# A change to a kernel

A Trainium2 kernel in raw Bass. Each change is traced through the code before it is run; then its result is given, and at the end why.

## The inputs

From the reference program:

~~~python
kernel_name = 'mk_gnn_ffn_d1_gnn_r64_75e456'
~~~

The reference program's inputs, by name, type and shape:

~~~text
x: float32 [10000, 1024]
src: int32 [5000]
dst: int32 [5000]
L0_gnn_rms_w: float32 [1024]
L0_gnn_W_down: float32 [1024, 256]
L0_gnn_Wl: float32 [256, 256]
L0_gnn_Wr: float32 [256, 256]
L0_gnn_att: float32 [4, 64]
L0_gnn_W_up: float32 [256, 1024]
L0_ffn_expert_tokens: float32 [8, 1024]
L0_ffn_W1: float32 [8, 1024, 64]
L0_ffn_b1: float32 [8, 64]
L0_ffn_W2: float32 [8, 64, 64]
L0_ffn_b2: float32 [8, 64]
L0_ffn_W3: float32 [8, 64, 1024]
L0_ffn_b3: float32 [8, 1024]
~~~

## The kernel

This version passes the check below. Parts that the changes do not touch are left out, as marked.

~~~python
from contextlib import ExitStack
import concourse.bass as bass
from concourse import mybir
N, D = 10000, 1024
E = 5000
HID, H = 256, 4
HD = HID // H
NE, EH = 8, 64
P, J = 125, 4
G = P * J
NG = N // G
KD = D // 128
KH = HID // 128
MF = NE * EH // 128
HALF = 512
# ... lines 16 to 19 left out
CB = 4
# ... lines 21 to 27 left out
HV = HID + H
FAR = -1.0e38
PAIRS = NE * NE
CAP = 10240
TT = 256
# ... lines 33 to 39 stand in the diff
SENT = 520
F32, F32R, BF16, I32 = mybir.dt.float32, mybir.dt.float32r, mybir.dt.bfloat16, mybir.dt.int32
ALU = mybir.AluOpType
ACT = mybir.ActivationFunctionType
AX = mybir.AxisListType
def wait(engine, sem, value):
    if isinstance(value, int) and value <= 0:
        return
    engine.wait_ge(sem, value)
def build(nc, x, src, dst, rms_w, w_down, wl, wr, att, w_up, tok, w1, b1, w2, b2, w3, b3, out):
    ctx = ExitStack()
    with ctx:
# ... lines 52 to 54 left out
        def run_of(at, *items):
            made = []
            for name, shape, dt in items:
                made.append(put(name, shape, dt, at))
                size = 2 if dt == BF16 else 4
                for n in shape[1:]:
                    size *= n
                at += (size + 31) // 32 * 32
            return (*made, at)
        def sem(name):
            return ctx.enter_context(nc.semaphore(name))
        psum = ctx.enter_context(nc.psum_tensor("psum", [128, 8 * HALF], F32))
        bank = [psum[:, HALF * i:HALF * (i + 1)] for i in range(8)]
        table = nc.dram_tensor("node_table", [TABLE, 2 * HID], F32)
        where_from = nc.dram_tensor("where_from", [N, 1], I32)
        rows_x1 = nc.dram_tensor("rows_x1", [N, ROW], F32)
        lists = nc.dram_tensor("lists", [(PAIRS + 1) * CAP, 1], I32)
        (att_bc, stat, mv, var, rstd, nbias, tok_st, tok_c, s0, sig, neg_half, pos_half, rmsw, tie, pair_mask,
         tri, not_before, ones, base, bcap, summing, m2_hi, m2_lo, from_idx, tok_id, score, rank, sel, slot,
         t_col, dup_mask, dup_rest, scat_idx, row_of_edge, idx_now, row_now, atb) = run_of(
# ... lines 75 to 77 left out
            ("tok_st", [128, KD, 128], F32R), ("tok_c", [128, KD, NE], F32), ("s0", [P, NG, J, NE], F32),
            ("sig", [P, NG, J], F32), ("neg_half", [P, J], F32), ("pos_half", [P, J], F32), ("rmsw", [128, KD], F32),
# ... lines 80 to 87 left out
        (dst_col, dst_next_col, src_idx, dst_idx, trash, last_of_chunk, eq_last, earlier,
         pe_pair, pexp, flags, through, chunk_flags, at0) = run_of(
            atb,
            ("dst_col", [P + 1, NC], F32), ("dst_next_col", [P, NC], F32), ("src_idx", [P, NC], I32),
            ("dst_idx", [P, NC], I32), ("trash", [P, 1], F32),
            ("last_of_chunk", [NC, 1], F32), ("eq_last", [P, NC], F32), ("earlier", [NC, NC], F32),
            ("pe_pair", [P, 2, H, NC], F32), ("pexp", [P, 2, H, NC], F32), ("flags", [2 * NC, 2, P], F32),
            ("through", [2 * NC, 2, P], F32), ("chunk_flags", [2 * NC, 2, H], F32))
        (beats, ties, onehot, steps, slot_f, edges_end) = run_of(
# ... lines 97 to 107 stand in the diff
            at0,
            ("ident", [128, 128], F32), ("b3_hl", [128, D], F32R), ("sel_t", [128, NE, NE], F32),
            ("b1p", [128, NE, NE], F32), ("b2p", [128, NE, NE], F32), ("b_raw", [128, 2, NE], F32),
            ("tile_tab", [1, 4, NT], I32))
        wup_hi, wup_lo, w1_tab, at2 = run_of(
            at1,
            ("wup_hi", [128, KH, D], F32R), ("wup_lo", [128, KH, D], F32R),
            ("w1_tab", [128, NE, 2, KD, EH], F32R))
        wup_raw = put("wup_raw", [128, KH, D], F32, at1 + KH * D * 4)
        w1_raw = put("w1_raw", [128, NE, 2, KD, EH], F32, at1 + 2 * KH * D * 4)
        xt_hi, xt_lo, _ = run_of(at1, ("xt_hi", [128, KD, TT], F32R), ("xt_lo", [128, KD, TT], F32R))
        w2_tab, at3 = run_of(at2, ("w2_tab", [128, SLOTS, 2 * EH], F32R))
        w2_raw = put("w2_raw", [128, SLOTS, 2 * EH], F32, at2)
        (ax, axn, axt_hi, axt_lo, ht_hi, ht_lo, trow, wd_hi, wd_lo, wlr_hi, wlr_lo, a_end) = run_of(
            at2,
            ("ax", [P, 2, J * D], F32), ("axn", [P, 2, J, D], F32),
# ... lines 124 to 126 left out
            ("wd_hi", [128, KD, HID], F32R), ("wd_lo", [128, KD, HID], F32R),
            ("wlr_hi", [128, KH, 2 * HID], F32R), ("wlr_lo", [128, KH, 2 * HID], F32R))
        wd_raw = put("wd_raw", [128, KD, HID], F32, a_end - 2 * KH * 2 * HID * 4 - KD * HID * 4)
        wlr_raw = put("wlr_raw", [128, KH, 2 * HID], F32, a_end - KH * 2 * HID * 4)
        (idx_rows, idx_f, tok_rows, b3_raw, b3_hi, b3_lo, own_rows, sc_t, sentinel, before_raw, ones_raw,
         rest_raw, bcap_i, p_i, setup_end) = run_of(
            at1,
            ("idx_rows", [2 * NC, 3, P + 1], I32), ("idx_f", [2 * NC, 3, P + 1], F32), ("tok_rows", [NE, D], F32),
            ("b3_raw", [2 * NE, D], F32), ("b3_hi", [2 * NE, D], F32R), ("b3_lo", [2 * NE, D], F32),
# ... lines 136 to 139 left out
        xls, xld, dst_row, at4 = run_of(
            at2, ("xls", [P + 1, NC, HV], F32), ("xld", [P, NC, HID], F32), ("dst_row", [P + 1, E], I32))
        td, msg, at5 = run_of(
            at4, ("td", [P, TD, CG, 2 * HID], F32), ("msg", [P, 2, 2, CG, HID], F32))
        zmat, _ = run_of(at5, ("zmat", [P, NC, NC], F32))
        wup_t, b_end = run_of(at5, ("wup_t", [128, KD, HID], F32))
        max_t, seg, tips, tip_row, carried, carried_t, _ = run_of(
            at4, ("max_t", [2 * NC, 2, P], F32), ("seg", [2 * NC, 2, 2, P], F32), ("tips", [2 * NC, 2, 2], F32),
            ("tip_row", [H, 3, 2 * NC], F32), ("carried", [H, 2, 2 * NC + 1], F32), ("carried_t", [2 * NC, 2, H], F32))
        (smat, tot, rden, lsb, carry, sums_end) = run_of(
            at4,
            ("smat", [P + 1, NC - 2 * CB, P], F32), ("tot", [P, CB, H], F32),
            ("rden", [P, CB, H], F32), ("lsb", [NC, HV], F32), ("carry", [NC, HV], F32))
        (cx1, cx2, agg, aggt_hi, aggt_lo, c_end) = run_of(
            at3,
            ("cx1", [P, J, ROW], F32), ("cx2", [P, J, ROW], F32), ("agg", [P, 2, J, HID], F32),
# ... lines 156 to 165 stand in the diff
        assert origin + max(a_end, b_end, r_end) <= nc.sbuf_usable_end, (a_end, b_end, r_end, nc.sbuf_usable_end - origin)
        consts = sem("consts")
        raw_idx, raw_small, raw_wa, raw_wlr, raw_wc = (
            sem("raw_idx"), sem("raw_small"), sem("raw_wa"), sem("raw_wlr"), sem("raw_wc"))
# ... lines 170 to 195 left out
        x1_put = [sem(f"x1_put{b}") for b in range(3)]
# ... lines 197 to 199 left out
        c_atp, c_ahi, c_alo, c_scm, c_up, c_upv = (
            sem("c_atp"), sem("c_ahi"), sem("c_alo"), sem("c_scm"), sem("c_up"), sem("c_upv"))
# ... lines 202 to 207 left out
        idx_loaded = [sem(f"idx_loaded{b}") for b in range(2)]
        r_clear, far_zero = sem("r_clear"), sem("far_zero")
        rows_in = [sem(f"rows_in{b}") for b in range(NR)]
        rows_out = [sem(f"rows_out{b}") for b in range(NR)]
# ... lines 212 to 220 stand in the diff
        t_g = table[0:N, :].rearrange("(g p j) d -> g p (j d)", p=P, j=J)
        t_half = table[:, :].rearrange("n (a d) -> (n a) d", a=2)
        t_edge = t_half[2 * N:2 * N + E, :].rearrange("(p c) d -> p c d", p=P)
        T_A, S_A, H_A, X_A = bank[0:3], bank[3], bank[4:6], bank[6:8]
# ... lines 225 to 227 left out
        T_R, H1, H2, Y = bank[0:2], bank[2], bank[3], bank[4:8]
        ranks = RK[0:P, 0:J * PAIRS].rearrange("p (j b) -> p j b", j=J)
        x1_g = rows_x1[:, :].rearrange("(g p j) d -> g p (j d)", p=P, j=J)
        def rows_of(t):
            return (t + NX // 2) % NX
        def w2_part(t, a):
            return st_w2[EH * a:EH * (a + 1), t % 2, :, EH * a:EH * (a + 1)]
# ... lines 235 to 238 left out
        WP0, WPIECES = 4, 2 * KH + KD
        def weight_piece(n):
            if n < 2 * KH:
                k, cols = n // 2, slice(HALF * (n % 2), HALF * (n % 2 + 1))
# ... lines 243 to 264 left out
        def _(sp):
# ... lines 266 to 270 left out
            for j in range(J):
                for rows in (slice(0, SPLIT), slice(SPLIT, P)):
                    sp.dma_start(ax[rows, 0, D * j:D * (j + 1)], x_g[0, rows, D * j:D * (j + 1)]
# ... lines 274 to 313 left out
            for k in range(KD):
# ... lines 315 to 320 left out
            def load_cx(g):
                for rows in (slice(0, SPLIT), slice(SPLIT, P)):
                    sp.dma_start(cx[g % 3][rows, :, 0:D],
                                 x_g[g, rows, :].rearrange("p (j d) -> p j d", j=J)).then_inc(cx_loaded[g % 3], 16)
# ... lines 325 to 327 left out
            def store_rows(b, par):
                sp.wait_ge(b_out, b + 1)
                for rows in (slice(0, SPLIT), slice(SPLIT, P)):
                    sp.dma_start(t_edge[rows, bass.ds(CB * b, CB), :], xld[rows, bass.ds(CB * b, CB), :]
# ... lines 332 to 339 left out
            def store_x1(g):
# ... lines 341 to 344 left out
                for rows in (slice(0, SPLIT), slice(SPLIT, P)):
                    sp.dma_start(x1_g[g, rows, :], cx[b][rows, :, :].rearrange("p j d -> p (j d)")
                                 ).then_inc(x1_put[b], 16)
            for g in range(NG):
                if 1 <= g and g + 2 < NG:
                    sp.wait_ge(x1_put[(g - 1) % 3], 32 * ((g - 1) // 3 + 1))
# ... lines 351 to 356 left out
            def load_list(t):
                off = sp.value_load(tile_tab[0:1, 0, t:t + 1], min_val=0, max_val=(PAIRS + 1) * CAP - TT)
                if t >= NI:
                    sp.wait_ge(rows_out[(t - NI) % NR], 32 * ((t - NI) // NR + 1))
                wait(sp, idx_loaded[t % 2], 16 * (t // 2))
                sp.dma_start(idx_in[:, t % NI, :],
                             lists[bass.ds(off, TT), :].rearrange("(p s) a -> p (s a)", s=NS)
                             ).then_inc(idx_loaded[t % 2], 16)
            def upper_w2(t):
                slot = sp.value_load(tile_tab[0:1, 2, t:t + 1], min_val=0, max_val=SLOTS - 1)
                wait(sp, r_h2, t - 1)
                wait(sp, w2_up, 16 * t)
                sp.dma_start(w2_part(t, 1).bitcast(F32),
                             w2_tab[EH:2 * EH, bass.ds(slot, 1), :].rearrange("p a (v k) -> p (a v) k", v=2).bitcast(F32)
                             ).then_inc(w2_up, 16)
            def load_w3(t):
# ... lines 373 to 379 stand in the diff
            sp.wait_ge(r_tab, 1)
            for par in range(2):
                sp.wait_ge(list_put[par], 16 * J * (NG // 2))
            for t in range(AHEAD):
                load_list(t)
            for b in range(3):
                sp.wait_ge(x1_put[b], 32 * ((NG - b + 2) // 3))
            load_w3(0)
            load_w3(1)
            sp.wait_ge(w2_lo, 1)
            sp.wait_ge(cleared, 2)
            upper_w2(0)
            load_w3(2)
            load_list(AHEAD)
            load_list(AHEAD + 1)
# ... lines 395 to 402 stand in the diff
                sp.wait_ge(rows_out[b], 32 * ((NT - b + NR - 1) // NR))
        @block.gpsimd
        def _(pool):
            pool.memset(idx_rows[:, :, :], -1)
            pool.memset(tok_st[:, :, :].bitcast(F32), 0.0)
            pool.memset(ident[:, :], 0.0).then_inc(consts, 1)
            pool.wait_ge(consts, 1)
            pool.affine_select(out=ident[:, :], in_=ident[:, :], compare_op=ALU.not_equal, fill=1.0, base=0,
# ... lines 411 to 500 left out
            def rstd_c(g):
                pool.wait_ge(c_var, g + 1)
                pool.tensor_tensor(cx[g % 3][:, :, D], var[:, g % 2, :], neg_half[:, :], ALU.pow
# ... lines 504 to 512 left out
            def lower_w2_table():
                pool.wait_ge(w2_hi, 1)
                pool.tensor_tensor(w2_tab[:, :, EH:2 * EH], w2_raw[:, :, EH:2 * EH], w2_tab[:, :, 0:EH].bitcast(F32),
                                   ALU.subtract).then_inc(w2_lo, 1)
# ... lines 517 to 532 left out
            def clear_rows(t):
                pool.memset(xb[:, rows_of(t), :, D:D + 2], 0.0).then_inc(r_clear, 1)
            def take_rows(t):
                b = t % NR
                if t >= NX:
                    pool.wait_ge(rows_out[(t - NX) % NR], 32 * ((t - NX) // NR + 1))
                wait(pool, rows_in[b], 32 * (t // NR))
                pool.wait_ge(idx_loaded[t % 2], 16 * (t // 2 + 1))
                if t < NX:
                    pool.wait_ge(far_zero, t + 1)
                else:
                    pool.wait_ge(r_clear, t - NX + 1)
                for s in range(NS):
                    pool.indirect_dma_start(
# ... lines 547 to 556 stand in the diff
                if t + NX < NT:
                    clear_rows(t + NX)
                wait(pool, rows_out[b], 32 * (t // NR))
                for s in range(NS):
                    pool.indirect_dma_start(
                        out=out[:, :],
                        out_offset=bass.IndirectOffsetOnAxis(ap=idx_in[:, t % NI, s:s + 1], axis=0),
                        in_=xb[:, rows_of(t), s, 0:D], in_offset=None, bounds_check=N - 1, oob_is_err=False
                    ).then_inc(rows_out[b], 16)
            for b in range(3):
# ... lines 567 to 580 stand in the diff
        @block.scalar
        def _(act):
            def norm(g, par, j):
                act.wait_ge(a_nb, g + 1)
                wait(act, a_tp, KD * (g - 1))
                act.activation(axn[:, par, j, :], ax[:, par, D * j:D * (j + 1)], ACT.Identity,
                               bias=nbias[:, par, j:j + 1], scale=rstd[:, par, j:j + 1]).then_inc(a_xn, 1)
            def high(g, k):
                t = KD * g + k
                act.wait_ge(a_tp, t + 1)
                wait(act, a_mm, t - 3)
                act.activation(axt_hi[:, k % 4, :], T_A[BANK_A[k]][:, 0:G], ACT.Copy).then_inc(a_hi, 1)
            def body(g, par):
                norms = {5: (0,), 6: (1,), 7: (2, 3)} if isinstance(g, int) and g == 0 else {j + 2: (j,) for j in range(J)}
                for k in range(2, KD):
# ... lines 596 to 601 left out
                for m in range(KH):
                    act.wait_ge(a_mm, KD * (g + 1))
                    wait(act, a_lr, J * (g - 1))
                    act.activation(ht_hi[:, par, m, :], H_A[m][:, 0:G], ACT.Copy).then_inc(a_hhi, 1)
                act.wait_ge(a_sc, g + 1)
                wait(act, a_sct, g)
                act.activation(sc_t[:, :], S_A[:, 0:G], ACT.Copy).then_inc(a_scp, 1)
# ... lines 609 to 615 left out
            def empty_lr(g, par, j):
                act.wait_ge(a_lr, J * g + j + 1)
                wait(act, t_stored[par], 16 * (g - par))
                act.activation(trow[:, par, 2 * HID * j:2 * HID * (j + 1)], X_A[0][0:P, :],
                               ACT.Copy).then_inc(a_ev_s, 1)
# ... lines 621 to 626 left out
            tok_t = X_A[1][:, 0:KD * NE].rearrange("p (k e) -> p k e", e=NE)
            act.activation(tok_c[:, :, :], tok_t, ACT.Copy)
            act.activation(tok_st[:, :, 0:NE], tok_t, ACT.Copy).then_inc(tok_split, 1)
# ... lines 630 to 634 left out
            act.activation(wlr_hi[:, :, :], wlr_raw[:, :, :], ACT.Copy).then_inc(wlr_split, 1)
            pairs(act, body, 2)
            store_table(NG - 2, 0)
            for half in range(2):
# ... lines 639 to 642 left out
                for rows in (slice(0, SPLIT), slice(SPLIT, P)):
                    act.dma_start(t_g[NG - 1, rows, columns], trow[rows, 1, columns]).then_inc(t_stored[1], 16)
            def split_piece(b):
                if b == WP0:
                    act.wait_ge(raw_wc, 16 * (1 + KD))
                hi, _, raw = weight_piece(b - WP0)
                act.activation(hi, raw, ACT.Copy).then_inc(b_split_s, 1)
            def body_b(b, t):
                if 0 <= b - WP0 < WPIECES:
                    split_piece(b)
                if b == WP0:
                    for n in range(4):
                        act.wait_ge(wupt_tp, n + 1)
                        act.activation(wup_t[:, 2 * n:2 * n + 2, :].rearrange("p k h -> p (k h)"), bank[4 + n], ACT.Copy
                                       ).then_inc(wupt_cp, 1)
                wait_gathered(act, b, t)
                act.activation(xld[:, bass.ds(CG * b, CG), :], td[:, t, :, 0:HID], ACT.Copy).then_inc(b_xld, 1)
                act.wait_ge(b_sum, b + 1)
                wait(act, b_red, 2 * (b - 1))
                act.activation(msg[:, t % 2, :, :, :], messages(t % 2), ACT.Copy, scale=SLOPE).then_inc(b_slope, 1)
# ... lines 663 to 666 left out
            with act.Fori(0, NB) as b:
                for q in range(CB):
                    for h in range(H):
                        piece = xld[:, bass.ds(CB * b + q, 1), HD * h:HD * (h + 1)].rearrange("p c d -> p (c d)")
                        last = act.activation(piece, piece, ACT.Copy,
                                              scale=pexp[:, 1, h, bass.ds(CB * b + q, 1)])
                last.then_inc(b_self, 1)
            def split_agg(g):
                for m in range(KH):
                    act.wait_ge(c_atp, KH * g + m + 1)
                    wait(act, c_up, 8 * (g - 1))
                    act.activation(aggt_hi[:, g % 2, m, :], T_C[m][:, 0:G], ACT.Copy).then_inc(c_ahi, 1)
            split_agg(0)
            for g in range(NG):
                if g + 1 < NG:
                    split_agg(g + 1)
                if g == S0:
                    act.wait_ge(raw_w2, 16 * 2)
                    act.activation(w2_tab[:, :, 0:EH], w2_raw[:, :, EH:2 * EH], ACT.Copy).then_inc(w2_hi, 1)
            def norm_r(t):
                b = rows_of(t)
                act.wait_ge(rows_in[t % NR], 32 * (t // NR + 1))
                wait(act, r_tp, 4 * t)
                for s in range(NS):
                    act.activation(xn[s][:, :], xb[:, b, s, 0:D], ACT.Identity, bias=xb[:, b, s, D + 1:D + 2],
                                   scale=xb[:, b, s, D:D + 1]).then_inc(r_xn, 1)
            def high_r(t, q):
                act.wait_ge(r_tp, 4 * t + q + 1)
                wait(act, r_h1, 4 * (t - 1) + q + 1)
                act.activation(xt_hi[:, 2 * q:2 * q + 2, :].rearrange("p k n -> p (k n)"), T_R[q % 2], ACT.Copy
                               ).then_inc(r_hi, 1)
            def gelu_1(t, pair):
                act.wait_ge(r_h1, 4 * (t + 1))
                wait(act, r_h1lo, t)
                act.activation(gl1[:, :], H1[:, 0:TT], ACT.Gelu, bias=b1_of(pair)).then_inc(r_g1, 1)
                act.wait_ge(r_g1, t + 1)
                wait(act, r_h2, t)
# ... lines 704 to 714 stand in the diff
                return b2p[:, :, :].rearrange("p i j -> p (i j)")[:, bass.ds(pair, 1)]
            def choose(t, pair):
                wait(act, r_y, 4 * (t - 1))
                act.activation(sel_st[:, t % 2, :],
                               sel_t[:, :, :].rearrange("p i j -> p (i j)")[:, bass.ds(pair, 1)].broadcast_to([128, 128]),
# ... lines 720 to 742 stand in the diff
            for t in range(NT):
                high_r(t, 2)
                high_r(t, 3)
                if t + 1 < NT:
                    norm_r(t + 1)
                pair = pair_of(t)
                gelu_1(t, pair)
                if t + 1 < NT:
                    high_r(t + 1, 0)
# ... lines 752 to 759 stand in the diff
                j, n = piece // 2, piece % 2
                dve.bn_stats(stat[:, j, 6 * n:6 * n + 6],
                             src_tile[:, HALF * n:HALF * (n + 1)]).then_inc(done, 1)
            def moments(g, par, bn_sem, aggr_sem, var_sem, scale, shift):
# ... lines 764 to 769 left out
                dve.tensor_scalar(var[:, par, :], mv[:, par, :, 1], scale, shift, ALU.mult, ALU.add
# ... lines 771 to 778 left out
            def bn_a(g, par, piece):
# ... lines 780 to 785 left out
                bn(g, par, piece, ax[:, par, D * (piece // 2):D * (piece // 2 + 1)], a_bn)
            dve.wait_ge(consts, 2)
            dve.tensor_tensor(summing[:, :], ident[:, 0:NE], ident[:, NE:2 * NE], ALU.add).then_inc(consts_v, 1)
# ... lines 789 to 793 left out
            dve.tensor_tensor(tok_st[:, :, NE:2 * NE], X_A[1][:, 0:KD * NE].rearrange("p (k e) -> p k e", e=NE),
                              tok_st[:, :, 0:NE].bitcast(F32), ALU.subtract).then_inc(tok_split, 1)
            def low(g, k):
                dve.wait_ge(a_hi, KD * g + k + 1)
                dve.tensor_tensor(axt_lo[:, k % 4, :], T_A[BANK_A[k]][:, 0:G], axt_hi[:, k % 4, :].bitcast(F32),
                                  ALU.subtract).then_inc(a_lo, 1)
            dve.wait_ge(raw_wa, 16 * 2)
            for k in range(KD):
                dve.tensor_scalar(wd_hi[:, k, :], wd_raw[:, k, :], rmsw[:, k:k + 1], None, ALU.mult
                                  ).then_inc(wd_split, 1)
            for k in range(KD):
                dve.wait_ge(wd_split, k + 1)
                last = dve.scalar_tensor_tensor(wd_lo[:, k, :], wd_raw[:, k, :], rmsw[:, k:k + 1],
                                                wd_hi[:, k, :].bitcast(F32), ALU.mult, ALU.subtract)
# ... lines 808 to 872 left out
            def score_part(g):
                dve.wait_ge(a_sct, g + 1)
                dve.wait_ge(a_sig, g + 1)
                dve.tensor_tensor(s0[:, bass.ds(g, 1), :, :].rearrange("p a j e -> p (a j) e"),
                                  S_A[0:P, 0:J * NE].rearrange("p (j e) -> p j e", j=J),
                                  sig[:, bass.ds(g, 1), :].rearrange("p a j -> p (a j)").unsqueeze(2)
                                  .broadcast_to([P, J, NE]), ALU.mult).then_inc(a_s0, 1)
# ... lines 880 to 883 left out
            def body(g, par):
# ... lines 885 to 906 left out
                for m in range(KH):
                    dve.wait_ge(a_hhi, KH * g + m + 1)
                    dve.tensor_tensor(ht_lo[:, par, m, :], H_A[m][:, 0:G],
                                      ht_hi[:, par, m, :].bitcast(F32), ALU.subtract).then_inc(a_hlo, 1)
# ... lines 911 to 929 left out
            def split_low(b):
# ... lines 931 to 934 left out
                dve.tensor_tensor(lo, raw, hi.bitcast(F32), ALU.subtract).then_inc(w1_split_v, 1)
            def routing_weights():
                dve.wait_ge(m2_mm, 1)
                product = bank[4][:, 0:KH * NE].rearrange("p (m e) -> p m e", m=KH)
                dve.tensor_copy(m2_hi[:, :, :], product).then_inc(m2_split, 1)
# ... lines 940 to 942 left out
            def sum_scores(b, t):
                if 0 <= b - WP0 < WPIECES:
                    split_low(b)
                if b == WP0 - 1:
                    dve.wait_ge(tok_tp, 2)
                    dve.scalar_tensor_tensor(tok_c[:, :, :], bank[4][:, 0:NE].unsqueeze(1).broadcast_to([128, KD, NE]),
                                             -1.0 / D, tok_c[:, :, :], ALU.mult, ALU.add).then_inc(tok_centred, 1)
# ... lines 950 to 956 left out
                rows = msg[:, par, :, :, :].rearrange("p k c d -> p (k c) d")
# ... lines 958 to 1012 left out
            for kind in range(2):
                dve.wait_ge(b_back, 2)
                dve.tensor_tensor(pe_pair[:, kind, :, :], pe_pair[:, kind, :, :],
                                  bank[2][0:P, 0:H * NC].rearrange("p (h c) -> p h c", h=H),
                                  ALU.subtract).then_inc(b_max, 1)
            dve.wait_ge(b_exp, 1)
            dve.tensor_copy(xls[0:P, :, HID:HV], pexp[:, 0, :, :].rearrange("p h c -> p c h"))
            def weigh(b):
                rows = xls[0:P, bass.ds(CB * b, CB), 0:HID].rearrange("p c (h d) -> p c h d", h=H)
                dve.tensor_tensor(rows, rows,
                                  pexp[:, 0, :, bass.ds(CB * b, CB)].rearrange("p h c -> p c h").unsqueeze(3)
                                  .broadcast_to([P, CB, H, HD]), ALU.mult).then_inc(b_v, 1)
# ... lines 1025 to 1037 left out
            def finish(b, par):
                sums = psum[0:P, 4 * HALF * par:4 * HALF * (par + 1)].rearrange("p (q n) -> p q n", q=CB)
                own = pexp[:, 1, :, bass.ds(CB * b, CB)].rearrange("p h c -> p c h")
                rows = xld[:, bass.ds(CB * b, CB), :]
# ... lines 1042 to 1046 left out
                dve.tensor_tensor(rows, sums[:, :, 0:HID], rows, ALU.add).then_inc(b_den, 1)
# ... lines 1048 to 1066 left out
            dve.memset(cx[2][:, :, D + 2:ROW], 0.0).then_inc(cleared, 1)
            def low_agg(g, m):
                dve.wait_ge(c_ahi, KH * g + m + 1)
                dve.tensor_tensor(aggt_lo[:, g % 2, m, :], T_C[m][:, 0:G], aggt_hi[:, g % 2, m, :].bitcast(F32),
                                  ALU.subtract).then_inc(c_alo, 1)
            def residual(g, u):
# ... lines 1073 to 1075 left out
                dve.wait_ge(c_up, 8 * g + u + 1)
# ... lines 1077 to 1098 left out
            def break_ties(g):
                dve.wait_ge(c_route, 7 * g + 2)
                dve.tensor_tensor(ties[:, :, :, :], ties[:, :, :, :],
                                  tie[:, :, :].unsqueeze(1).broadcast_to([P, J, NE, NE]), ALU.mult).then_inc(c_route, 1)
# ... lines 1103 to 1111 left out
            def both(g):
                dve.wait_ge(c_route, 7 * g + 6)
                dve.tensor_tensor(ties[:, :, :, :], sel[:, :, :].unsqueeze(3).broadcast_to([P, J, NE, NE]),
                                  sel[:, :, :].unsqueeze(2).broadcast_to([P, J, NE, NE]), ALU.mult).then_inc(c_route, 1)
# ... lines 1116 to 1180 left out
            dve.tensor_tensor(count, ranks[:, 0, :], bcap[:, :], ALU.subtract).then_inc(r_col, 1)
            dve.wait_ge(r_col, 1)
            dve.tensor_scalar(tiles_of.bitcast(I32), count, float(TT - 1), None, ALU.add).then_inc(r_col, 1)
# ... lines 1184 to 1206 left out
            dve.tensor_scalar(col[:, 3:4], col[:, 3:4], float(CAP // TT - 1), float(TT), ALU.min, ALU.mult)
# ... lines 1208 to 1213 left out
            dve.tensor_copy(tile_tab[:, :, :], SC[0:1, 0:4 * 128].rearrange("a (q t) -> a q t", q=4)[:, :, 0:NT]
                            ).then_inc(r_tab, 1)
            def low_r(t, q):
                dve.wait_ge(r_hi, 4 * t + q + 1)
                dve.tensor_tensor(xt_lo[:, 2 * q:2 * q + 2, :].rearrange("p k n -> p (k n)"), T_R[q % 2],
                                  xt_hi[:, 2 * q:2 * q + 2, :].rearrange("p k n -> p (k n)").bitcast(F32),
                                  ALU.subtract).then_inc(r_lo, 1)
            def low_1(t):
# ... lines 1222 to 1232 stand in the diff
                piece = xb[:, rows_of(t), s, HALF * n:HALF * (n + 1)]
                dve.scalar_tensor_tensor(piece, Y[u], 0.5, piece, ALU.mult, ALU.add).then_inc(r_res, 1)
            def first_of(t):
                return dve.value_load(tile_tab[0:1, 1, t:t + 1], min_val=0, max_val=SLOTS - 1)
            def second_of(t):
                return dve.value_load(tile_tab[0:1, 2, t:t + 1], min_val=0, max_val=SLOTS - 1)
            def stage_w1(t, a, e):
                wait(dve, r_h1, 4 * (t - 1))
                dve.tensor_copy(
                    st_w1[:, t % 2, :, :, EH * a:EH * (a + 1)].rearrange("p v k h -> p (v k) h"),
                    w1_tab[:, bass.ds(e + a, 1), :, :, :].rearrange("p e v k h -> p (e v k) h")).then_inc(r_w1, 1)
            def lower_w2(t, e):
                wait(dve, r_h2, t - 1)
                dve.tensor_copy(w2_part(t, 0),
                                w2_tab[0:EH, bass.ds(e, 1), :].rearrange("p a (v k) -> p (a v) k", v=2)
                                ).then_inc(r_w2, 1)
            for b in range(3):
                dve.wait_ge(x1_put[b], 32 * ((NG - b + 2) // 3))
            dve.memset(st_w2[:, :, :, :].bitcast(F32), 0.0).then_inc(cleared, 1)
# ... lines 1252 to 1260 left out
            for t in range(NT):
                more = t + 1 < NT
# ... lines 1263 to 1269 left out
                if t >= 1:
                    result(t - 1, 0)
                    result(t - 1, 1)
                if more:
# ... lines 1274 to 1280 stand in the diff
            for u in range(4):
                result(NT - 1, u)
        @block.tensor
        def _(pe):
            def product(out_ap, left, right, start, stop):
                pe.matmul(out_ap, left[0], right[0], start=start, stop=False, skip_group_check=True)
                pe.matmul(out_ap, left[0], right[1], start=False, stop=False, skip_group_check=True)
                return pe.matmul(out_ap, left[1], right[0], start=False, stop=stop, skip_group_check=True)
            def small_setup():
                pe.wait_ge(setup_v, 3)
                for n in range(3):
                    last = pe.transpose(X_A[0][0:P + 1, NC * n:NC * (n + 1)], idx_f[0:NC, n, :], ident[0:NC, 0:NC])
                last.then_inc(setup_t, 1)
            def turn(g, par, k):
                t = KD * g + k
# ... lines 1296 to 1298 left out
                for j in range(J):
                    last = pe.transpose(T_A[BANK_A[k]][:, P * j:P * (j + 1)], axn[:, par, j, 128 * k:128 * (k + 1)],
                                        ident[0:P, 0:P])
                last.then_inc(a_tp, 1)
            def score_products(g, k):
                for n, right in enumerate((axt_hi, axt_lo)):
                    last = pe.matmul(S_A[:, 0:G], tok_st[:, k, :], right[:, k % 4, :], start=k == 0 and n == 0,
                                     stop=k == KD - 1 and n == 1, skip_group_check=True)
                if k == KD - 1:
                    last.then_inc(a_sc, 1)
            def score_sums(g):
# ... lines 1310 to 1312 left out
                for j in range(J):
                    last = pe.matmul(S_A[0:P, NE * j:NE * (j + 1)], sc_t[:, P * j:P * (j + 1)], summing[:, :],
                                     start=True, stop=True, skip_group_check=True)
                last.then_inc(a_sct, 1)
            def left_right(g, par, j):
# ... lines 1318 to 1323 left out
                for m in range(KH):
                    rows = slice(P * j, P * (j + 1))
                    last = product(X_A[j % 2][0:P, :], (ht_hi[:, par, m, rows], ht_lo[:, par, m, rows]),
                                   (wlr_hi[:, m, :], wlr_lo[:, m, :]), m == 0, m == KH - 1)
                last.then_inc(a_lr, 1)
            def body(g, par):
                for k in range(KD):
                    if k + 2 < KD:
                        turn(g, par, k + 2)
                    pe.wait_ge(a_lo, KD * g + k + 1)
# ... lines 1334 to 1340 left out
                    for m in range(KH):
                        cols = slice(128 * m, 128 * (m + 1))
                        last = product(H_A[m][:, 0:G], (wd_hi[:, k, cols], wd_lo[:, k, cols]),
                                       (axt_hi[:, k % 4, :], axt_lo[:, k % 4, :]), k == 0, k == KD - 1)
# ... lines 1345 to 1373 left out
            def turn_up():
                pe.wait_ge(tok_centred, 1)
                pe.wait_ge(raw_wc, 16 * (1 + KD))
# ... lines 1377 to 1408 left out
            for q in range(2):
                pe.transpose(bank[q][0:2 * NC, 0:P], pexp[:, 0, 2 * q:2 * q + 2, :].rearrange("p h c -> p (h c)"),
                             ident[0:P, 0:P]).then_inc(b_max_t, 1)
# ... lines 1412 to 1422 left out
            for q in range(2):
                pe.transpose(bank[2][0:P, 2 * NC * q:2 * NC * (q + 1)], max_t[:, q, :],
                             ident[0:2 * NC, 0:2 * NC]).then_inc(b_back, 1)
# ... lines 1426 to 1432 left out
            pe.matmul(bank[4][0:NC, 0:HV], earlier[:, :], lsb[:, :], start=True, stop=True,
                      skip_group_check=True).then_inc(b_l, 1)
# ... lines 1435 to 1453 left out
            def scores(g):
                pe.wait_ge(c_alo, KH * (g + 1))
                wait(pe, c_score, g)
                for j in range(J):
                    rows = slice(P * j, P * (j + 1))
# ... lines 1459 to 1463 left out
            def up(g, u):
                wait(pe, c_upv, 8 * g + u - 3)
                j, n = u // 2, u % 2
                for m in range(KH):
                    rows, cols = slice(P * j, P * (j + 1)), slice(HALF * n, HALF * (n + 1))
                    last = product(UP[u % 4][0:P, :], (aggt_hi[:, g % 2, m, rows], aggt_lo[:, g % 2, m, rows]),
                                   (wup_hi[:, m, cols], wup_lo[:, m, cols]), m == 0, m == KH - 1)
                last.then_inc(c_up, 1)
# ... lines 1472 to 1476 left out
            def ranks_in(g):
                pe.wait_ge(c_oh, g + 1)
                pe.matmul(ranks, tri[:, 0:P], onehot[:, g % 2, :, :], start=False, stop=False, skip_group_check=True)
# ... lines 1480 to 1482 left out
            def ranks_past(g):
                pe.wait_ge(c_prod, 2 * g + 1)
                pe.matmul(ranks, not_before[:, 0:P], onehot[:, g % 2, :, :], start=False, stop=False,
                          skip_group_check=True)
# ... lines 1487 to 1491 left out
            pe.matmul(ranks, ones[0:P, 0:P], base[:, :].unsqueeze(1).broadcast_to([P, J, PAIRS]), start=True, stop=False,
                      skip_group_check=True)
# ... lines 1494 to 1513 left out
            for q, source in enumerate((4, 5, 6, 7)):
                last = pe.transpose(SC[0:1, 128 * q:128 * q + P], ties[:, 2, 0, source:source + 1], ident[0:P, 0:P])
            last.then_inc(r_row, 1)
            def turn_r(t, q):
                wait(pe, r_lo, 4 * t + q - 1)
                if q == 0:
                    pe.wait_ge(r_xn, NS * (t + 1))
                for k in range(2):
                    for s in range(NS):
                        last = pe.transpose(T_R[q % 2][:, TT * k + 128 * s:TT * k + 128 * (s + 1)],
                                            xn[s][:, 128 * (2 * q + k):128 * (2 * q + k + 1)], ident[:, :])
                last.then_inc(r_tp, 1)
            def hidden1(t, q):
                pe.wait_ge(r_lo, 4 * t + q + 1)
                if q == 0:
                    pe.wait_ge(r_w1, 2 * (t + 1))
                    wait(pe, r_g1, t)
                for k in (2 * q, 2 * q + 1):
                    last = product(H1[:, 0:TT], (st_w1[:, t % 2, 0, k, :], st_w1[:, t % 2, 1, k, :]),
                                   (xt_hi[:, k, :], xt_lo[:, k, :]), k == 0, k == KD - 1)
                last.then_inc(r_h1, 1)
            def hidden2(t):
                pe.wait_ge(r_w2, t + 1)
                pe.wait_ge(w2_up, 16 * (t + 1))
                wait(pe, r_g2, t)
                pe.wait_ge(r_h1lo, t + 1)
                weights = st_w2[:, t % 2, 0, :], st_w2[:, t % 2, 1, :]
                product(H2[:, 0:TT], weights, (h1_hi[:, :], h1_lo[:, :]), True, True).then_inc(r_h2, 1)
            def down(t, u):
# ... lines 1543 to 1558 stand in the diff
                turn_r(t, 2)
                hidden1(t, 0)
                turn_r(t, 3)
                hidden1(t, 1)
                hidden1(t, 2)
# ... lines 1564 to 1567 left out
                if t + 1 < NT:
# ... lines 1569 to 1574 left out
            for u in range(4):
                down(NT - 1, u)
_INS = ["x", "src", "dst", "L0_gnn_rms_w", "L0_gnn_W_down", "L0_gnn_Wl", "L0_gnn_Wr", "L0_gnn_att", "L0_gnn_W_up",
        "L0_ffn_expert_tokens", "L0_ffn_W1", "L0_ffn_b1", "L0_ffn_W2", "L0_ffn_b2", "L0_ffn_W3", "L0_ffn_b3"]
def kernel(**inputs):
# ... lines 1580 to 1588 left out
    args.append(nc.dram_tensor("out_0", (N, D), F32, kind="ExternalOutput").ap())
# ... lines 1590 to 1592 left out
~~~

## The check

Each version is built for the chip and then run in the instruction-level simulator with its race detector on. The run must end, and the outputs must be finite and agree with the reference within bounds. A version can fail by a data race, a semaphore race, a deadlock, NaN or inf, wrong values, a read of memory that it has not written, or a refusal by the build. The simulator fills memory that was never written with NaN and refuses most reads of bytes that still belong to an earlier tile.

## Change 1, to the kernel above

~~~diff
--- before.py
+++ after.py
@@ -33,7 +33,7 @@
 NS = TT // 128
 NT = (N + NE * (NE - 1) // 2 * (TT - 1)) // TT
 NX, NI, AHEAD = 8, 16, 5
-NR, N3 = 4, 3
+NR, N3 = 4, 4
 ROW = D + 8
 SLOTS = NE - 1
 LAST_PAIR = (NE - 2) * NE + NE - 1
@@ -97,11 +97,10 @@
             atb,
             ("beats", [P, J, NE, NE], F32), ("ties", [P, J, NE, NE], F32), ("onehot", [P, 2, J, PAIRS], F32R),
             ("steps", [P, J, PAIRS], F32), ("slot_f", [P, J], F32))
-        (gl1, h1_hi, h1_lo, gl2, h2_hi, h2_lo, sel_st, routed_end) = run_of(
+        (gl1, h1_hi, h1_lo, gl2, sel_st, routed_end) = run_of(
             0,
             ("gl1", [128, TT], F32), ("h1_hi", [128, TT], F32R), ("h1_lo", [128, TT], F32R),
-            ("gl2", [128, TT], F32), ("h2_hi", [128, 2, TT], F32R), ("h2_lo", [128, 2, TT], F32R),
-            ("sel_st", [128, 2, 128], F32R))
+            ("gl2", [128, 2, TT], F32), ("sel_st", [128, 2, 128], F32R))
         xn1, xn_end = run_of(routed_end, ("xn1", [128, D], F32))
         idx_in = put("idx_in", [128, NI, NS], I32, edges_end)
         (ident, b3_hl, sel_t, b1p, b2p, b_raw, tile_tab, at1) = run_of(
@@ -156,10 +155,10 @@
             ("aggt_hi", [128, 2, KH, G], F32R), ("aggt_lo", [128, 2, KH, G], F32R))
         at_cx0 = (nc.sbuf_usable_end - origin - J * ROW * 4) // 32 * 32
         cx = [put("cx0", [P, J, ROW], F32, at_cx0), cx1, cx2]
-        xb, xn0, w3_raw, st_w1, st_w2, st_w3, r_end = run_of(
+        xb, xn0, w3_raw, st_w1, st_w2, r_end = run_of(
             at3,
             ("xb", [128, NX, NS, ROW], F32), ("xn0", [128, D], F32), ("w3_raw", [128, N3, D], F32),
-            ("st_w1", [128, 2, 2, KD, 128], F32R), ("st_w2", [128, 2, 2, 128], F32R), ("st_w3", [128, N3, 2, D], F32R))
+            ("st_w1", [128, 2, 2, KD, 128], F32R), ("st_w2", [128, 2, 2, 128], F32R))
         xn = [xn0, xn1]
         assert c_end <= at_cx0 and edges_end + NI * NS * 4 <= at0 and xn_end <= at0, (c_end, at_cx0, edges_end, xn_end, at0)
         assert sums_end <= at_cx0
@@ -212,9 +211,8 @@
         r_xn, r_tp, r_hi, r_lo, r_h1, r_g1, r_h1hi, r_h1lo = (
             sem("r_xn"), sem("r_tp"), sem("r_hi"), sem("r_lo"), sem("r_h1"), sem("r_g1"), sem("r_h1hi"),
             sem("r_h1lo"))
-        r_h2, r_g2, r_h2hi, r_h2lo, r_y, r_res = (
-            sem("r_h2"), sem("r_g2"), sem("r_h2hi"), sem("r_h2lo"), sem("r_y"), sem("r_res"))
-        r_w1, r_w2, r_w3hi, r_w3lo, r_sel = sem("r_w1"), sem("r_w2"), sem("r_w3hi"), sem("r_w3lo"), sem("r_sel")
+        r_h2, r_g2, r_y, r_res = sem("r_h2"), sem("r_g2"), sem("r_y"), sem("r_res")
+        r_w1, r_w2, r_sel = sem("r_w1"), sem("r_w2"), sem("r_sel")
         w2_up, w3_in = sem("w2_up"), sem("w3_in")
         x_g = x.rearrange("(g p j) d -> g p (j d)", p=P, j=J)
         out_g = out.rearrange("(g p j) d -> g p (j d)", p=P, j=J)
@@ -373,7 +371,7 @@
                 for a in range(2):
                     slot = sp.value_load(tile_tab[0:1, 1 + a, t:t + 1], min_val=0, max_val=SLOTS - 1)
                     if a == 0:
-                        wait(sp, r_w3lo, t - N3 + 1)
+                        wait(sp, r_y, 4 * (t - N3 + 1))
                         wait(sp, w3_in, 32 * t)
                     sp.dma_start(w3_raw[EH * a:EH * (a + 1), t % N3, :],
                                  w3[bass.ds(slot + a, 1), :, :].rearrange("e h n -> (e h) n")).then_inc(w3_in, 16)
@@ -395,8 +393,8 @@
             for t in range(NT):
                 if t + 1 < NT:
                     upper_w2(t + 1)
-                if t + N3 < NT:
-                    load_w3(t + N3)
+                if t + N3 - 1 < NT:
+                    load_w3(t + N3 - 1)
                 if t + AHEAD + 2 < NT:
                     load_list(t + AHEAD + 2)
             for b in range(NR):
@@ -547,10 +545,6 @@
                         out=xb[:, rows_of(t), s, :], out_offset=None, in_=rows_x1[:, :],
                         in_offset=bass.IndirectOffsetOnAxis(ap=idx_in[:, t % NI, s:s + 1], axis=0),
                         bounds_check=N - 1, oob_is_err=False).then_inc(rows_in[b], 16)
-            def lower_w3(t):
-                pool.wait_ge(r_w3hi, t + 1)
-                pool.tensor_tensor(st_w3[:, t % N3, 1, :], w3_raw[:, t % N3, :], st_w3[:, t % N3, 0, :].bitcast(F32),
-                                   ALU.subtract).then_inc(r_w3lo, 1)
             def put_rows(t):
                 b = t % NR
                 pool.wait_ge(r_res, 4 * (t + 1))
@@ -567,14 +561,11 @@
                 pool.wait_ge(x1_put[b], 32 * ((NG - b + 2) // 3))
             take_rows(0)
             take_rows(1)
-            lower_w3(0)
             for t in range(2, AHEAD):
                 take_rows(t)
             for t in range(NT):
                 if t + AHEAD < NT:
                     take_rows(t + AHEAD)
-                if t >= 1:
-                    lower_w3(t)
                 if t >= 1:
                     put_rows(t - 1)
             put_rows(NT - 1)
@@ -704,11 +695,8 @@
                 act.activation(h1_hi[:, :], gl1[:, :], ACT.Copy).then_inc(r_h1hi, 1)
             def gelu_2(t, pair):
                 act.wait_ge(r_h2, t + 1)
-                wait(act, r_h2lo, t)
-                act.activation(gl2[:, :], H2[:, 0:TT], ACT.Gelu, bias=b2_of(pair)).then_inc(r_g2, 1)
-                act.wait_ge(r_g2, t + 1)
                 wait(act, r_y, 4 * (t - 1))
-                act.activation(h2_hi[:, t % 2, :], gl2[:, :], ACT.Copy).then_inc(r_h2hi, 1)
+                act.activation(gl2[:, t % 2, :], H2[:, 0:TT], ACT.Gelu, bias=b2_of(pair)).then_inc(r_g2, 1)
             def b1_of(pair):
                 return b1p[:, :, :].rearrange("p i j -> p (i j)")[:, bass.ds(pair, 1)]
             def b2_of(pair):
@@ -720,23 +708,7 @@
                                ACT.Copy).then_inc(r_sel, 1)
             def pair_of(t):
                 return act.value_load(tile_tab[0:1, 3, t:t + 1], min_val=0, max_val=PAIRS - 1)
-            def upper_w3(t):
-                act.wait_ge(w3_in, 32 * (t + 1))
-                wait(act, r_y, 4 * (t - N3 + 1))
-                act.activation(st_w3[:, t % N3, 0, :], w3_raw[:, t % N3, :], ACT.Copy).then_inc(r_w3hi, 1)
-            def zero_rows(t):
-                act.activation(xb[:, rows_of(t), :, :].rearrange("p s d -> p (s d)"),
-                               ident[:, 0:1].broadcast_to([128, NS * ROW]), ACT.Copy, scale=0.0).then_inc(far_zero, 1)
-            act.activation(b_raw[:, 0, 0:1], ident[:, 0:1], ACT.Gelu)
-            act.wait_ge(c_up, 8 * NG)
-            for t in range(NX // 2):
-                zero_rows(t)
-            for b in range(3):
-                act.wait_ge(x1_put[b], 32 * ((NG - b + 2) // 3))
-            for t in range(NX // 2, NX):
-                zero_rows(t)
             act.wait_ge(r_tab, 1)
-            upper_w3(0)
             norm_r(0)
             high_r(0, 0)
             high_r(0, 1)
@@ -752,8 +724,6 @@
                     high_r(t + 1, 1)
                 gelu_2(t, pair)
                 choose(t, pair)
-                if t + 1 < NT:
-                    upper_w3(t + 1)
         @block.vector
         def _(dve):
             def bn(g, par, piece, src_tile, done):
@@ -1222,11 +1192,6 @@
                 dve.wait_ge(r_h1hi, t + 1)
                 wait(dve, r_h2, t)
                 dve.tensor_tensor(h1_lo[:, :], gl1[:, :], h1_hi[:, :].bitcast(F32), ALU.subtract).then_inc(r_h1lo, 1)
-            def low_2(t):
-                dve.wait_ge(r_h2hi, t + 1)
-                wait(dve, r_y, 4 * (t - 1))
-                dve.tensor_tensor(h2_lo[:, t % 2, :], gl2[:, :], h2_hi[:, t % 2, :].bitcast(F32), ALU.subtract
-                                  ).then_inc(r_h2lo, 1)
             def result(t, u):
                 s, n = u // 2, u % 2
                 dve.wait_ge(r_y, 4 * t + u + 1)
@@ -1274,7 +1239,6 @@
                     lower_w2(t + 1, e)
                     low_r(t + 1, 0)
                     low_r(t + 1, 1)
-                low_2(t)
                 if t >= 1:
                     result(t - 1, 2)
                     result(t - 1, 3)
@@ -1543,16 +1507,14 @@
                 s, n = u // 2, u % 2
                 if u == 0:
                     pe.wait_ge(r_sel, t + 1)
-                    pe.wait_ge(r_w3hi, t + 1)
-                    pe.wait_ge(r_w3lo, t + 1)
-                    pe.wait_ge(r_h2lo, t + 1)
+                    pe.wait_ge(w3_in, 32 * (t + 1))
+                    pe.wait_ge(r_g2, t + 1)
                 wait(pe, r_res, 4 * (t - 1) + u + 1)
                 rows = slice(128 * s, 128 * (s + 1))
                 pe.matmul(Y[u], sel_st[:, t % 2, :], b3_hl[:, HALF * n:HALF * (n + 1)], start=True, stop=False,
                           skip_group_check=True)
-                product(Y[u], (h2_hi[:, t % 2, rows], h2_lo[:, t % 2, rows]),
-                        (st_w3[:, t % N3, 0, HALF * n:HALF * (n + 1)], st_w3[:, t % N3, 1, HALF * n:HALF * (n + 1)]),
-                        False, True).then_inc(r_y, 1)
+                pe.matmul(Y[u], gl2[:, t % 2, rows], w3_raw[:, t % N3, HALF * n:HALF * (n + 1)], start=False, stop=True,
+                          skip_group_check=True).then_inc(r_y, 1)
             turn_r(0, 0)
             turn_r(0, 1)
             for t in range(NT):
~~~

### Trace

1. The diff, hunk by hunk.
   - `N3` 3 to 4: slots of `w3_raw`.
   - Layout at offset 0: `h2_hi`, `h2_lo` go, `gl2` becomes `[128, 2, TT]`; `sel_st`, `routed_end`, `xn1` move down.
   - Layout at `at3`: `st_w3` goes, `w3_raw` grows, `st_w1` and `st_w2` move up.
   - Semaphores `r_h2hi`, `r_h2lo`, `r_w3hi`, `r_w3lo` go.
   - sp `load_w3`: waits on `r_y` in place of `r_w3lo`. sp loop: `load_w3(t + N3 - 1)`.
   - pool: `lower_w3` and its calls go.
   - act: `gelu_2` writes `gl2[:, t % 2, :]` once; `upper_w3`, `zero_rows`, a warming Gelu, a wait on `c_up`, waits on `x1_put` and both `zero_rows` loops go.
   - dve: `low_2` and its call go.
   - pe `down`: waits on `w3_in` and `r_g2`, one matmul of `gl2` with `w3_raw` into `Y[u]`.

2. Layout at offset 0, per partition. Before: `gl1` 1024, `h1_hi` 1024, `h1_lo` 1024, `gl2` 1024, `h2_hi` 2048, `h2_lo` 2048, `sel_st` 1024, so `routed_end` = 9216 and `xn1` spans 9216 to 13312. After: 3072 + 2048 + 1024 = 6144, and `xn1` spans 6144 to 10240. Does `xn1` land on live constants? Every byte below 13312 was already overwritten in the routed phase by the passing code. The first `xn1` write, in `norm_r(0)`, still follows `rows_in` for tile 0, which needs the lists and the table of step 8's chain. No new tenant is hit on the printed lines.

3. Layout at `at3`. `xb` takes 8·2·1032·4 = 66048, `xn0` 4096, so `w3_raw` starts 70144 past `at3` and its four slots take 16384. `st_w1` moves up 4096, and `st_w3` frees 3·2·1024·4 = 24576. `r_end` falls, so the `sbuf_usable_end` assertion still holds. `c_end` lies at 2·16512 + 8192 + 2·8000 = 57216 past `at3`, below `w3_raw`. `cx0` sits at the top of memory, and sp has waited for every `x1_put` before `load_w3(0)`. That closes the reuse for `w3_raw`; dve waits for the same stores before the printed `st_w2` memset.

4. `load_w3` reuse. sp loads tiles 0, 1, 2 before the loop, then `load_w3(t + 3)` at trip t: trip 0 loads tile 3 into slot 3, with `wait(sp, r_y, 4 * 0)` skipped since the slot is fresh. Tile 4 goes into slot 0 after `r_y >= 4`, meaning all four `down(0, u)` matmuls have completed. For tile 50 the wait is 4·47, the end of tile 46, the earlier user of slot 2. `wait(sp, w3_in, 32 * t)` keeps the two DMAs of each tile distinct from those of the next. The last trips stop at `t + N3 - 1 < NT`, so all NT tiles are loaded once. sp cannot overtake here.

5. `gl2`. `gelu_2(t)` waits `r_h2 >= t + 1`, so H2 is written, and `r_y >= 4 * (t - 1)`, so `down(t - 2)` has left slot `t % 2`. pe waits `r_g2 >= t + 1` before reading. `hidden2(t)` waits `r_g2 >= t` before overwriting H2. Each old reader has its gate.

6. Operands of the new matmul. `gl2[:, t % 2, rows]` is `[128, 128]` F32 in SBUF and `w3_raw` `[128, 512]` F32, output one PSUM bank `Y[u]`. The matmul ahead carries `start=True` with F32R operands and the new one `start=False, stop=True`, so it adds to the same columns. The stationary and moving operands share a dtype within each instruction. The Trainium skill's PSUM page limits one output to one 2 KiB bank, and 512 fp32 fills exactly that. `w3_in >= 32 * (t + 1)` covers both halves' DMA increments of 16.

7. The removed semaphores: `r_w3hi`, `r_w3lo`, `r_h2hi`, `r_h2lo` have no printed user left in `load_w3`, `gelu_2`, `down`, or the pool loop. No waiter is orphaned there.

8. The block removed from act also held `zero_rows`, whose instruction ended in `.then_inc(far_zero, 1)`. Its two loops ran t = 0..3 and 4..7, giving `far_zero` = 8. Does anyone still wait on it? `take_rows` is not in the diff:
   `if t < NX: pool.wait_ge(far_zero, t + 1)`.
   pool calls `take_rows(0)`, so it waits for `far_zero >= 1`. By hand: `rows_out` is skipped since t < NX, `wait(pool, rows_in[0], 0)` is skipped, `idx_loaded[0] >= 16` is met by `load_list(0)`, then `far_zero >= 1` is required. `far_zero` appears in printed code only at its creation, in this wait, and in the removed increment. The old eight increments match the largest wait, `take_rows(7)` wanting 8, so the removed function accounts for the whole count.

9. Following the stall. pool stays ahead of its first gather, so `rows_in[0]` remains 0. act, after `r_tab`, enters `norm_r(0)` and waits `rows_in[0] >= 32`. pe at `turn_r(0, 0)` waits `r_xn >= 2`, which act does not post. dve can get as far as `low_r(0, 0)`, waiting for `r_hi`. sp can fill lists until `load_list(16)` asks for `rows_out`, or stops sooner at `load_w3(4)` on `r_y >= 4` or `upper_w2(2)` on `r_h2 >= 1`. No engine remaining can raise `far_zero`. The Trainium skill's page on hangs names exactly an unsatisfiable semaphore wait as a kernel-level hang.

10. The zeroing itself is lost too: rows skipped by `oob_is_err=False` would leave `xb` unwritten and feed `xn` and the residual. That lies behind the gate of `take_rows(0)`, so it is not reached. Removing act's `c_up` and `x1_put` waits likewise exposes nothing before `norm_r(0)`, which is gated by `rows_in`.

11. Weighing. Space, slot reuse, PSUM banks and the new matmul close on printed lines. The orphaned `far_zero` wait is certain on every schedule and is met before any routed gather, ahead of the unwritten-`xb` hazard. The only reservation is an unseen increment of `far_zero` in omitted lines, which the exact count of eight makes improbable. The run is expected to stop with pool waiting in `take_rows(0)`.

Verdict before the run: it deadlocks (chance of passing: 3 in 100).

### Result

The version deadlocked.

~~~text
DeadlockException: Deadlock detected!
simulate(): machine quiescent with 39 timeline(s) still parked — deadlock:
  core 0 I-13476: parked on SemWait { wait: SyncWait { sync_type: semaphore, id: 237, ant_name: Some("r_hi"), wait_mode: sem_ge_imm, wait_value: Some(1), wait_reg: None }, receive_overhead_ns: 7 }
  core 0 I-20953: parked on SemWait { wait: SyncWait { sync_type: semaphore, id: 235, ant_name: Some("r_xn"), wait_mode: sem_ge_imm, wait_value: Some(2), wait_reg: None }, receive_overhead_ns: 29 }
[cut]
~~~

## Trying a fix

Steps 8 and 9 found this fault. `r_hi` at 1 is `low_r(0, 0)`, and `r_xn` at 2 is `turn_r(0, 0)`; both stand behind `norm_r(0)`. The message is cut before any `far_zero` wait. Removing `zero_rows` set it off; its eight increments and writes must return.

~~~diff
--- before.py
+++ after.py
@@ -709,4 +709,14 @@
             def pair_of(t):
                 return act.value_load(tile_tab[0:1, 3, t:t + 1], min_val=0, max_val=PAIRS - 1)
+            def zero_rows(t):
+                act.activation(xb[:, rows_of(t), :, :].rearrange("p s d -> p (s d)"),
+                               ident[:, 0:1].broadcast_to([128, NS * ROW]), ACT.Copy, scale=0.0).then_inc(far_zero, 1)
+            act.wait_ge(c_up, 8 * NG)
+            for t in range(NX // 2):
+                zero_rows(t)
+            for b in range(3):
+                act.wait_ge(x1_put[b], 32 * ((NG - b + 2) // 3))
+            for t in range(NX // 2, NX):
+                zero_rows(t)
             act.wait_ge(r_tab, 1)
             norm_r(0)
~~~

Eight activations again raise `far_zero` to 8 and fill every slot of `xb` before its gather; `c_up` and `x1_put` guard the bytes they overwrite, as in the passing kernel. `xb` has not moved. The direct `w3_raw` matmul, the two `gl2` slots and the four weight slots run for the first time, so a hidden race remains possible, but their printed gates close. The warming Gelu stays out because no result needs it. Chance of passing: 87 in 100.

The patched version passed the check.

The run confirms that restored zeroing and increments clear the deadlock; the patched version was not run on a chip. The patch cures the fault and keeps the direct `w3_raw` matmul, two `gl2` slots and four weight slots. It gives up only the removal of `zero_rows`, its calls and the `c_up` and `x1_put` waits. The run does not test those waits alone. The Gelu on `b_raw` stays out, and the pass shows that the check does not need it.

## Why change 1 failed

The deciding rule comes from the code: a wait needs an increment that reaches its value. Before the change, the two loops on act supplied one for each of the first NX calls of `take_rows`, and each increment also marked its `xb` tile as zeroed. The change removed all eight increments and left the waits, so pool could not pass `take_rows(0)`. A chip would hang too; the Trainium skill's page on debugging hangs lists unsatisfiable semaphore waits as a cause. This was not run on a chip.

The trace in hindsight. The trace's verdict was right. Step 8 decided it, pairing the removed `far_zero` increment with the wait left in `take_rows`; step 9 named the semaphores of both parks that the message prints. Steps 8 and 11 rested on the left-out lines holding no other `far_zero` increment that would free pool, and the runs bear that out. The further hazard of step 10, gathered rows skipped over unwritten `xb`, was not reached in the failing run; the patched version lacks it, since `zero_rows` writes those tiles again. The arguments of steps 2 to 6 still apply to the patched version, which keeps those edits and passed the check.

To carry over. When a change deletes a helper along with the path it seems to serve, list every semaphore that the helper increments and look for waits on it in code that the diff does not touch, such as `far_zero` in `take_rows`.
